# A change to a kernel

A Trainium2 kernel in raw Bass. Each change is traced through the code before it is run; then its result is given, and at the end why.

## The inputs

From the reference program:

~~~python
kernel_name = 'mk_flamingo_gated_d1_seqx_r8_f01f62'
~~~

The reference program's inputs, by name, type and shape:

~~~text
x: float32 [4, 256, 256]
fside_BxS2xS2_0: float32 [4, 256, 256]
ctx_1024: float32 [4, 256, 128]
g_xattn: float32 [1]
g_ffn: float32 [1]
L0_ffn_expert_wealth: float32 [8]
L0_ffn_conf_W: float32 [8, 256]
L0_ffn_conf_b: float32 [8]
L0_ffn_base_gate: float32 [256, 896]
L0_ffn_base_up: float32 [256, 896]
L0_ffn_base_down: float32 [896, 256]
L0_ffn_gate_A: float32 [8, 256, 64]
L0_ffn_gate_B: float32 [8, 64, 896]
L0_ffn_up_A: float32 [8, 256, 64]
L0_ffn_up_B: float32 [8, 64, 896]
L0_ffn_down_A: float32 [8, 896, 64]
L0_ffn_down_B: float32 [8, 64, 256]
~~~

## The kernel

This version passes the check below. Parts that the changes do not touch are left out, as marked.

~~~python
from contextlib import ExitStack
import concourse.bass as bass
from concourse import mybir
ALU = mybir.AluOpType
ACT = mybir.ActivationFunctionType
F32 = mybir.dt.float32
F32R = mybir.dt.float32r
I32 = mybir.dt.int32
U32 = mybir.dt.uint32
BF16 = mybir.dt.bfloat16
AX_X = mybir.AxisListType.X
P = 128
EPS = 1e-6
LN_EPS = 1e-5
QMAX = 127.0
ROUND = 1.5 * 2.0 ** 23
BIG = 3.0e38
GE = 2
def pair_tiles(pairs, groups):
    return (pairs + groups * (P - 1)) // P
def products_of(m):
    def split_product(outs, hi, lo, whi, wlo, first, last):
        n = len(outs)
        for i in range(n):
            m.matmul(outs[i], hi, whi[i], start=first, stop=False, skip_group_check=True)
        for i in range(n):
            m.matmul(outs[i], hi, wlo[i], start=False, stop=False, skip_group_check=True)
        for i in range(n):
            ins = m.matmul(outs[i], lo, whi[i], start=False, stop=last, skip_group_check=True)
        return ins
    return split_product
def build(nc, x, fside, ctxw, g_xattn, g_ffn, wealth, conf_W, conf_b,
          base_gate, base_up, base_down, gate_A, gate_B, up_A, up_B, down_A, down_B, xn, gun, yg, out):
    NB, S, H = x.shape
    I2 = ctxw.shape[2]
    E, _, R = gate_A.shape
    I = base_gate.shape[1]
    ER = E * R
    SCALING = 16.0 / 64.0
    TB = S // P
    NT = NB * TB
    HC, EC, IC = H // P, ER // P, I // P
    IH = I // 2
    K = 2
    NG = K * NT
    PAIRS = NG * P
    G = E // GE
    GR = GE * R
    PT = pair_tiles(PAIRS, G)
    assert yg.shape[0] == PAIRS + PT * P and GR == P and NG * P == 2 * NB * S
    assert PT % 2 == 1
    assert TB == 2 and HC == 2 and I2 == P and ER == 512 and IH <= 512 and fside.shape[1] == S
    stack = ExitStack()
    with stack:
        def sem(name):
            return stack.enter_context(nc.semaphore(name))
        def sb(name, shape, dt=F32, scope=stack):
            return scope.enter_context(nc.sbuf_tensor(name, shape, dt))
        def ps(name, shape, dt=F32, scope=stack):
            return scope.enter_context(nc.psum_tensor(name, shape, dt))
# ... lines 61 to 71 left out
        RING, RW = 4, 512
# ... lines 73 to 80 left out
        base_scope = ExitStack()
        Wbase_hi = sb("Wbase_hi", [P, 2, HC, I], F32R, base_scope)
        Wbase_lo = sb("Wbase_lo", [P, 2, HC, I], F32R, base_scope)
        part1 = ExitStack()
        with part1:
            def s1(name, shape, dt=F32):
                return sb(name, shape, dt, part1)
# ... lines 88 to 157 left out
            with quant:
                sb("x2_rows", [P, 2, NB, H], F32, quant)
                x2T_hi = sb("x2T_hi", [P, NB, HC, S], F32R, quant)
                x2T_lo = sb("x2T_lo", [P, NB, HC, S], F32R, quant)
                brow = sb("brow", [P, 2, 2, I], F32, quant)
                early = ExitStack()
                with early:
# ... lines 165 to 168 left out
            def s2(name, shape, dt=F32):
                return sb(name, shape, dt, part2)
# ... lines 171 to 186 left out
        base_scope.close()
        bin_scope = ExitStack()
        with bin_scope:
            bin_ = sb("bin", [P, 2, 2, I], F32, bin_scope)
        part3 = ExitStack()
        with part3:
            yr = sb("yr", [P, K, NT, H], F32, part3)
        psum = ExitStack()
        with psum:
            A = [ps(f"bank{i}", [P, 512], F32, psum) for i in range(8)]
        X2 = [A[3], A[4], A[5], A[7]]
        psum = ExitStack()
        with psum:
            Ab = [ps(f"bankb{i}", [P, 1024], BF16, psum) for i in range(8)]
        psum = ExitStack()
        with psum:
            pG = ps("pG", [P, 2, 512], F32, psum)
            pU = ps("pU", [P, 2, 512], F32, psum)
            pT = ps("pT", [P, 2, 512], F32, psum)
            pY = ps("pY", [P, 512], F32, psum)
            pX = ps("pX", [P, 512], F32, psum)
        d_c, d_small = sem("d_c"), sem("d_small")
        d_x, d_w = [sem(f"d_x{b}") for b in range(NB)], [sem(f"d_w{b}") for b in range(NB)]
        d_xn = sem("d_xn")
        d_raw = [sem(f"d_raw{i}") for i in range(RING)]
        s_ident, s_identb, s_ones, s_tiebreak = sem("s_ident"), sem("s_identb"), sem("s_ones"), sem("s_tiebreak")
        s_whi, s_wlo = sem("s_whi"), sem("s_wlo")
        s_stat, s_var, s_std, s_rstd, s_xn = sem("s_stat"), sem("s_var"), sem("s_std"), sem("s_rstd"), sem("s_xn")
        s_wT, s_xT1, s_cT, s_aT = sem("s_wT"), sem("s_xT1"), sem("s_cT"), sem("s_aT")
        s_wamax, s_xamax, s_camax = sem("s_wamax"), sem("s_xamax"), sem("s_camax")
        s_ratio, s_sq, s_srs = sem("s_ratio"), sem("s_sq"), sem("s_srs")
        s_diag, s_bc, s_smooth, s_am1, s_inv1 = sem("s_diag"), sem("s_bc"), sem("s_smooth"), sem("s_am1"), sem("s_inv1")
        s_scaled, s_clip, s_q1i, s_q1Tp, s_q1T = sem("s_scaled"), sem("s_clip"), sem("s_q1i"), sem("s_q1Tp"), sem("s_q1T")
        s_diagw, s_wbc, s_wrow, s_mm1, s_deq1 = sem("s_diagw"), sem("s_wbc"), sem("s_wrow"), sem("s_mm1"), sem("s_deq1")
        s_sg, s_a = sem("s_sg"), sem("s_a")
        s_ratio2, s_sq2, s_srs2 = sem("s_ratio2"), sem("s_sq2"), sem("s_srs2")
        s_diag2, s_bc2, s_inv2 = sem("s_diag2"), sem("s_bc2"), sem("s_inv2")
        s_scaled2, s_clip2, s_q2i, s_q2Tp, s_q2T = sem("s_scaled2"), sem("s_clip2"), sem("s_q2i"), sem("s_q2Tp"), sem("s_q2T")
        s_diagc, s_cbc, s_crow, s_mm2, s_deq2, s_x1 = sem("s_diagc"), sem("s_cbc"), sem("s_crow"), sem("s_mm2"), sem("s_deq2"), sem("s_x1")
        s_gate, s_sc2g = sem("s_gate"), sem("s_sc2g")
        s_bg, s_bu, s_bgc, s_buc = sem("s_bg"), sem("s_bu"), sem("s_bgc"), sem("s_buc")
        d_bn = [sem("d_bn0"), sem("d_bn1")]
        s_var2, s_std2, s_x2 = sem("s_var2"), sem("s_std2"), sem("s_x2")
        s_x2Tp, s_x2hi, s_x2lo, s_cWTp, s_cWT = sem("s_x2Tp"), sem("s_x2hi"), sem("s_x2lo"), sem("s_cWTp"), sem("s_cWT")
        s_confT, s_confTc, s_conf = sem("s_confT"), sem("s_confTc"), sem("s_conf")
        s_logit, s_sig, s_dif, s_share = sem("s_logit"), sem("s_sig"), sem("s_dif"), sem("s_share")
        s_zero, s_warm, s_rounder = sem("s_zero"), sem("s_warm"), sem("s_rounder")
        s_before, s_onesb, s_iota = sem("s_before"), sem("s_onesb"), sem("s_iota")
        s_before0 = sem("s_before0")
        s_pickb, s_rank, s_atrow, s_attrib, s_sorted, s_plan = (sem("s_pickb"), sem("s_rank"), sem("s_atrow"), sem("s_attrib"),
                                                               sem("s_sorted"), sem("s_plan"))
        d_xin, d_y = sem("d_xin"), sem("d_y")
        d_bin = [sem("d_bin0"), sem("d_bin1")]
        s_gadd, s_uadd = sem("s_gadd"), sem("s_uadd")
        s_direct = sem("s_direct")
        s_xT, s_xhi, s_xlo = sem("s_xT"), sem("s_xhi"), sem("s_xlo")
        s_A, s_xac, s_xaT, s_xahi, s_xalo = sem("s_A"), sem("s_xac"), sem("s_xaT"), sem("s_xahi"), sem("s_xalo")
        s_g, s_u, s_silu, s_h = sem("s_g"), sem("s_u"), sem("s_silu"), sem("s_h")
        s_hT, s_hhi, s_hlo = sem("s_hT"), sem("s_hhi"), sem("s_hlo")
        s_Wd = sem("s_Wd")
        s_down, s_zc, s_zT, s_zhi, s_zlo, s_y, s_yc = (sem("s_down"), sem("s_zc"), sem("s_zT"), sem("s_zhi"), sem("s_zlo"),
                                                       sem("s_y"), sem("s_yc"))
        d_rows = [[sem(f"d_rows{b}_{k}") for k in range(K)] for b in range(NB)]
        s_out1, s_second, d_out = sem("s_out1"), sem("s_second"), sem("d_out")
        s_sum = [sem(f"s_sum{b}") for b in range(NB)]
        chunks = []
        def view(n):
            return raw[:, n % RING, :]
        def add(moves, hi, lo, width):
            chunks.append((moves, hi, lo, width))
        def add_rows(source, hi, lo):
            for i in range(2):
                cols = slice(i * IH, (i + 1) * IH)
                add([(view(len(chunks))[:, 0:IH], source[:, cols])], hi[:, cols], lo[:, cols], IH)
        for gu, w in enumerate((base_gate, base_up)):
            for c in range(HC):
                add_rows(w[c * P:(c + 1) * P, :], Wbase_hi[:, gu, c, :], Wbase_lo[:, gu, c, :])
        for c in range(HC):
            for gu, w in enumerate((gate_A, up_A)):
                add([(view(len(chunks)).rearrange("p (e r) -> p e r", e=E), w[:, c * P:(c + 1) * P, :].rearrange("e h r -> h e r"))],
                    WA_hi[:, c, gu].rearrange("p g r -> p (g r)"), WA_lo[:, c, gu].rearrange("p g r -> p (g r)"), ER)
        CH_A = len(chunks)
        for gu, w in enumerate((gate_B, up_B)):
            for g in range(G):
                add_rows(w[GE * g:GE * (g + 1)].rearrange("e r i -> (e r) i"), WB_hi[:, gu, g, :], WB_lo[:, gu, g, :])
        CH_B = len(chunks)
        for c in range(IC):
            add([(view(len(chunks)).rearrange("p (e r) -> p e r", e=E), down_A[:, c * P:(c + 1) * P, :].rearrange("e i r -> i e r"))],
                WdA_hi[:, c].rearrange("p g r -> p (g r)"), WdA_lo[:, c].rearrange("p g r -> p (g r)"), ER)
        CH_DA = len(chunks)
        for g in range(0, G, 2):
            add([(view(len(chunks)).rearrange("p (g h) -> p g h", g=2), down_B[GE * g:GE * (g + 2)].rearrange("(g a) r h -> (a r) g h", a=GE))],
                WdB_hi[:, g:g + 2, :].rearrange("p g h -> p (g h)"), WdB_lo[:, g:g + 2, :].rearrange("p g h -> p (g h)"), 2 * H)
        CH_1 = len(chunks)
        for c0 in range(0, IC, 2):
            c1 = min(c0 + 2, IC)
            w = (c1 - c0) * H
            add([(view(len(chunks))[:, 0:w].rearrange("p (c h) -> p c h", h=H),
                  base_down[c0 * P:c1 * P, :].rearrange("(c p) h -> p c h", p=P))],
                Wd_hi[:, c0:c1, 0:H], Wd_lo[:, c0:c1, 0:H], w)
        NCH = len(chunks)
        landed = []
        for n in range(NCH):
            landed.append((landed[n - RING] if n >= RING else 0) + 16 * len(chunks[n][0]))
        PRE = NT - 2
        def results(b, k):
            g0 = (k * NT + TB * b) * P
            return yg[g0:g0 + TB * P, :].rearrange("(t p) h -> p t h", p=P)
        def factors_bank(b, w):
            return A[4] if b == 0 and w == 1 else A[b]
        block = stack.enter_context(nc.Block())
        @block.sync
        def _(sp):
            xv = x.rearrange("b (j p) h -> p (b j) h", p=P)
            for b in range(NB):
                sp.dma_start(xs_all[:, 2 * b:2 * b + 2, :], xv[:, 2 * b:2 * b + 2, :]).then_inc(d_x[b], 16)
            for n, (moves, _, _, _) in enumerate(chunks):
                if n >= RING:
                    sp.wait_ge(s_wlo, n - RING + 1)
                for dst, src in moves:
                    sp.dma_start(dst, src).then_inc(d_raw[n % RING], 16)
            sp.wait_ge(d_y, 16 * PT)
            for b in range(NB):
                for k in range(K):
                    sp.dma_start(yr[:, k, TB * b:TB * (b + 1), :], results(b, k)).then_inc(d_rows[b][k], 16)
            ov = out.rearrange("b (j p) h -> b p j h", p=P)
            for b in range(NB):
                sp.wait_ge(s_sum[b], 1)
                sp.dma_start(ov[b], xs_all[:, TB * b:TB * (b + 1), :]).then_inc(d_out, 16)
            sp.wait_ge(d_out, 16 * NB)
        @block.gpsimd
        def _(pool):
            g = nc.gpsimd
            g.memset(ident[:, :], 0.0).then_inc(s_zero, 1)
            g.memset(ones[:, :], 1.0).then_inc(s_ones, 1)
            pool.wait_ge(s_zero, 1)
            g.affine_select(out=ident[:, :], in_=ident[:, :], compare_op=ALU.not_equal, fill=1.0, base=0,
                            pattern=[[-1, P]], channel_multiplier=1).then_inc(s_ident, 1)
            pool.wait_ge(s_ident, 1)
            g.tensor_copy(identb[:, :], ident[:, :]).then_inc(s_identb, 1)
            g.memset(before[:, :], 1.0).then_inc(s_before0, 1)
            pool.wait_ge(s_before0, 1)
            g.affine_select(out=before[:, :], in_=before[:, :], compare_op=ALU.is_ge, fill=0.0, base=-1,
                            pattern=[[1, P]], channel_multiplier=-1).then_inc(s_before, 1)
            pool.wait_ge(s_before, 1)
            g.tensor_copy(beforeb[:, :], before[:, :]).then_inc(s_before, 1)
            g.memset(onesb[:, :], 1.0).then_inc(s_onesb, 1)
            for i, value in enumerate((ROUND, -ROUND)):
                g.memset(rounder[:, i:i + 1], value).then_inc(s_rounder, 1)
            for e in range(E):
# ... lines 337 to 340 left out
            def split_lo(n):
                _, hi, lo, width = chunks[n]
                src = raw[:, n % RING, 0:width]
                if n >= CH_1:
                    src = src.rearrange("p (c h) -> p c h", h=H)
                pool.wait_ge(s_whi, n + 1)
                g.tensor_tensor(lo, src, hi, ALU.subtract).then_inc(s_wlo, 1)
            lo_done = [0]
            def lo(count):
                for _ in range(count):
                    split_lo(lo_done[0])
                    lo_done[0] += 1
            def spread(n, factors):
                return (diag[:, 0:n, :], ident[:, :].unsqueeze(1).to_broadcast([P, n, P]), factors.unsqueeze(2).to_broadcast([P, n, P]),
                        ALU.mult)
# ... lines 356 to 364 left out
            for b in range(NB):
                pool.wait_ge(s_inv1, b + 1)
                if b == 0:
                    pool.wait_ge(s_bc, 2 * NB)
                else:
                    pool.wait_ge(s_wbc, b)
                g.tensor_tensor(*spread(2, sc1[:, b, 2:4])).then_inc(s_diagw, 1)
# ... lines 372 to 383 left out
            for b in range(NB):
                pool.wait_ge(s_inv2, b + 1)
                if b == 0:
                    pool.wait_ge(s_bc2, NB)
                else:
                    pool.wait_ge(s_cbc, b)
                g.tensor_tensor(*spread(2, sc2[:, b, 2:4])).then_inc(s_diagc, 1)
                lo(1)
            lo(CH_1 - lo_done[0])
            def gather(j):
                if j:
                    pool.wait_ge(s_xT, j)
                g.indirect_dma_start(out=xin[:, :], out_offset=None, in_=xn,
                                     in_offset=bass.IndirectOffsetOnAxis(ap=tok[:, j:j + 1], axis=0)).then_inc(d_xin, 16)
            def gather_base(j):
                if j >= 3:
                    pool.wait_ge(s_gadd, j - 1)
                    pool.wait_ge(s_uadd, j - 1)
                g.indirect_dma_start(out=bin_[:, j % 2].rearrange("p a i -> p (a i)"), out_offset=None, in_=gun,
                                     in_offset=bass.IndirectOffsetOnAxis(ap=tok[:, j:j + 1], axis=0)).then_inc(d_bin[j % 2], 16)
            def scatter(j):
                pool.wait_ge(s_yc, j + 1)
                g.indirect_dma_start(out=yg, out_offset=bass.IndirectOffsetOnAxis(ap=dest[:, j:j + 1], axis=0),
                                     in_=yb[:, :], in_offset=None).then_inc(d_y, 16)
# ... lines 408 to 426 left out
            for b in range(0, NB, 2):
                pool.wait_ge(s_out1, TB * (b + 1))
                pool.wait_ge(s_second, b // 2 + 1)
                bt = slice(TB * b, TB * (b + 1))
                g.tensor_tensor(xs_all[:, bt, :], xs_all[:, bt, :], yr[:, 1, bt, :], ALU.add).then_inc(s_sum[b], 1)
        @block.scalar
        def _(act):
# ... lines 434 to 445 left out
            def split(count, end=CH_1):
                for _ in range(count):
                    if done[0] >= end:
                        break
                    n = done[0]
                    _, hi, _, width = chunks[n]
                    src = raw[:, n % RING, 0:width]
                    if n >= CH_1:
                        src = src.rearrange("p (c h) -> p c h", h=H)
                    act.wait_ge(d_raw[n % RING], landed[n])
                    a.copy(hi, src).then_inc(s_whi, 1)
                    done[0] += 1
            done = [0]
# ... lines 459 to 463 left out
            split(4)
            def integers(b, clip, read, made, to, frm):
                act.wait_ge(clip, b + 1)
                if b >= 2:
                    act.wait_ge(read, b - 1)
                a.activation(to, frm, ACT.Identity, bias=rounder[:, 1:2]).then_inc(made, 1)
            def row_copy(b, made, used, copied):
                act.wait_ge(made, b + 1)
                if b >= 2:
                    act.wait_ge(used, b - 1)
                a.copy(wrow[:, b % 2, :], A[6 + b % 2][:, 0:S]).then_inc(copied, 1)
            act.wait_ge(s_rounder, 2)
            a.activation(warm[:, :], ones[:, 0:1], ACT.Silu).then_inc(s_warm, 1)
# ... lines 477 to 493 left out
                a.activation(hq[:, b % 2, :, 0:I2], hq[:, b % 2, :, 0:I2], ACT.Silu).then_inc(s_sg, 1)
            act.wait_ge(d_small, 80)
            a.activation(gates[:, :], gin[:, :], ACT.Tanh).then_inc(s_gate, 1)
            split(3)
            act.wait_ge(s_ratio2, 1)
            a.activation(s_rs2[:, 1], tmp4[:, :], ACT.Sqrt).then_inc(s_sq2, 1)
            for step in range(NB + 2):
                if step < NB:
                    for i in range(4):
                        act.wait_ge(s_inv2, step + 1)
                        a.activation(q2[:, step, i, :], q2[:, step, i, :], ACT.Identity, scale=inv2[:, step, i:i + 1],
                                     bias=rounder[:, 0:1]).then_inc(s_scaled2, 1)
                b = step - 1
                if 0 <= b < NB:
                    integers(b, s_clip2, s_q2Tp, s_q2i, q2i[:, b % 2], q2[:, b])
                b = step - 2
                if 0 <= b < NB:
                    act.wait_ge(s_q2Tp, b + 1)
                    if b >= 2:
                        act.wait_ge(s_mm2, b - 1)
                    a.copy(q2T[:, b % 2], Ab[b % 2][:, 0:2 * S].rearrange("p (a s) -> p a s", a=2)).then_inc(s_q2T, 1)
                    row_copy(b, s_cbc, s_deq2, s_crow)
                    if b < 2:
                        split(2)
            def x2_hi(b):
                act.wait_ge(s_x2Tp, b + 1)
                a.dma_start(xn[b * S:(b + 1) * S, :].rearrange("(t p) h -> p t h", p=P), q1[:, 0:2, b, :]).then_inc(d_xn, 16)
                a.copy(x2T_hi[:, b].rearrange("p c s -> p (c s)"), X2[b][:, :]).then_inc(s_x2hi, 1)
            act.wait_ge(s_q2i, NB)
            for b in range(NB):
                act.wait_ge(s_var2, b + 1)
                a.activation(rstd2[:, TB * b:TB * (b + 1)], mv2[:, TB * b:TB * (b + 1), 1], ACT.Sqrt).then_inc(s_std2, 1)
                if b >= 1:
                    x2_hi(b - 1)
                split(2)
            def base_out(t):
                for gu, (made, copied, pp) in enumerate(((s_bg, s_bgc, pG), (s_bu, s_buc, pU))):
                    act.wait_ge(made, t + 1)
                    if t >= 2 and gu == 0:
                        act.wait_ge(d_bn[t % 2], 16 * (t // 2))
                    elif t == 0 and gu == 0:
                        act.wait_ge(s_x1, NB)
                    a.copy(brow[:, t % 2, gu].rearrange("p (a i) -> p a i", a=2), pp[:, :, 0:IH]).then_inc(copied, 1)
                act.wait_ge(s_bgc, t + 1)
                act.wait_ge(s_buc, t + 1)
                a.dma_start(gun[t * P:(t + 1) * P, :], brow[:, t % 2].rearrange("p a i -> p (a i)")).then_inc(d_bn[t % 2], 16)
            x2_hi(NB - 1)
            base_out(0)
            for b in range(NB):
                act.wait_ge(s_confT, b + 1)
                a.copy(confT[:, b, :], A[6 - b % 2][0:E, 0:S]).then_inc(s_confTc, 1)
            act.wait_ge(s_logit, 1)
            a.activation(bids[:, :, :], bids[:, :, :], ACT.Sigmoid).then_inc(s_sig, 1)
            split(2)
            base_out(1)
            split(2)
            base_out(2)
            act.wait_ge(s_dif, 1)
            a.activation(share[:, 0, :], dif[:, :], ACT.Sigmoid).then_inc(s_share, 1)
            a.activation(share[:, 1, :], dif[:, :], ACT.Sigmoid, scale=-1.0).then_inc(s_share, 1)
            for t in range(3, PRE):
                split(3)
                base_out(t)
            split(CH_1)
            act.wait_ge(s_plan, 1)
            act.wait_ge(d_xn, 16 * NB)
            act.wait_ge(s_share, 3)
            def x_hi(j):
                act.wait_ge(s_xT, j + 1)
                if not (isinstance(j, int) and j == 0):
                    act.wait_ge(s_A, j)
                if isinstance(j, int) and j == 1:
                    act.wait_ge(s_direct, 1)
                a.copy(xT_hi[:, :, :].rearrange("p c q -> p (c q)"), pX[:, 0:H]).then_inc(s_xhi, 1)
            def xa_hi(j, first=False):
                act.wait_ge(s_xaT, j + 1)
                if not first:
                    act.wait_ge(s_u, j)
                a.copy(xaT_hi[:, :, :].rearrange("p a q -> p (a q)"), pX[:, H:H + 2 * P]).then_inc(s_xahi, 1)
            def group(j):
                src = gid[0:1, j:j + 1] if isinstance(j, int) else gid[0:1, bass.ds(j, 1)]
                return act.value_load(src, min_val=0, max_val=G - 1)
            def down_A_group(j, i, g):
                if isinstance(j, int) and j == 0:
                    act.wait_ge(s_wlo, CH_DA)
                else:
                    act.wait_ge(s_down, j)
                to, w = ((Wd_hi, WdA_hi), (Wd_lo, WdA_lo))[i]
                a.copy(to[:, :, H:H + GR], w[:, :, bass.ds(g, 1), :].rearrange("p c a r -> p c (a r)")).then_inc(s_Wd, 1)
            def silu(j):
                act.wait_ge(s_gadd, j + 1)
                a.activation(gb[:, :], gb[:, :], ACT.Silu).then_inc(s_silu, 1)
            def h_hi(j, first=False):
                act.wait_ge(s_hT, j + 1)
                if not first:
                    act.wait_ge(s_down, j)
                a.copy(hT_hi[:, :, :].rearrange("p c q -> p (c q)"),
                       pT[:, :, :].rearrange("p a q -> p (a q)")[:, 0:I]).then_inc(s_hhi, 1)
            def z_hi(j, first=False):
                act.wait_ge(s_zT, j + 1)
                if not first:
                    act.wait_ge(s_y, j)
                a.copy(zT_hi[:, :], pX[:, 0:P]).then_inc(s_zhi, 1)
            def tile(j, back2=True, back3=True, last=False):
                g = group(j - 1)
                h_hi(j - 1, not back2)
                if back2:
                    z_hi(j - 2, not back3)
                down_A_group(j - 1, 0, g)
                down_A_group(j - 1, 1, g)
                if not last:
                    x_hi(j + 1)
                silu(j)
                if not last:
                    xa_hi(j + 1)
# ... lines 609 to 636 left out
        def _(dve):
# ... lines 638 to 640 left out
            def link(ins):
                ins.then_inc(s_chain, 1)
                chains[0] += 1
                dve.wait_ge(s_chain, chains[0])
# ... lines 645 to 650 left out
            link(ins)
            v.tensor_scalar(mv[:, :, 1], mv[:, :, 1], LN_EPS, None, ALU.add).then_inc(s_var, 1)
            for b in range(NB):
                dve.wait_ge(s_wT, b + 1)
# ... lines 655 to 682 left out
            def smooth(b):
                dve.wait_ge(s_xn, NT)
                dve.wait_ge(d_w[b], 16)
                for w in range(2):
                    dve.wait_ge(s_bc, 2 * b + 1 + w if b == 0 else 2 * b + 2)
                    qv = q1[:, 2 * w:2 * w + 2, b, :]
                    v.tensor_tensor(qv, qv, factors_bank(b, w)[:, w * H:(w + 1) * H].unsqueeze(1).to_broadcast([P, 2, H]), ALU.mult).then_inc(s_smooth, 1)
                dve.wait_ge(s_smooth, 2 * b + 2)
                v.tensor_reduce(am1[:, b, :], q1[:, :, b, :], AX_X, ALU.max, apply_absolute_value=True).then_inc(s_am1, 1)
                dve.wait_ge(s_am1, b + 1)
                scales(am1[:, b, :], inv1[:, b, :], sc1[:, b, :], s_inv1, b)
            def scales(am, inv, sc, s_inv, b):
                link(v.tensor_scalar(am, am, EPS, None, ALU.max))
                v.tensor_scalar(sc, am, 1.0 / QMAX, None, ALU.mult)
                link(v.reciprocal(inv, am))
                v.tensor_scalar(inv, inv, QMAX, None, ALU.mult).then_inc(s_inv, 1)
            def clip1(b):
                dve.wait_ge(s_scaled, 4 * b + 4)
                qf = q1[:, :, b, :]
                v.tensor_scalar(qf, qf, ROUND + QMAX, ROUND - QMAX, ALU.min, ALU.max).then_inc(s_clip, 1)
            def q1T_copy(b):
                dve.wait_ge(s_q1Tp, b + 1)
                if b >= 2:
                    dve.wait_ge(s_mm1, b - 1)
                v.tensor_copy(q1T[:, b % 2].rearrange("p a c s -> p (a c s)"), Ab[b % 2][:, :]).then_inc(s_q1T, 1)
            def deq1(b):
                dve.wait_ge(s_mm1, b + 1)
                dve.wait_ge(s_wrow, b + 1)
                if b >= 2:
                    dve.wait_ge(s_a, b - 1)
                for j in range(TB):
                    ins = v.scalar_tensor_tensor(out=hq[:, b % 2, j, :], in0=A[4 + b % 2][:, j * S:(j + 1) * S],
                                                 scalar=sc1[:, b, j:j + 1], in1=wrow[:, b % 2, :], op0=ALU.mult, op1=ALU.mult)
                ins.then_inc(s_deq1, 1)
# ... lines 717 to 736 left out
            def smooth2(b):
                dve.wait_ge(s_bc2, b + 1)
                dve.wait_ge(d_c, 16 * NB)
                link(v.tensor_tensor(q2[:, b].rearrange("p (w j) q -> p w j q", w=2), q2[:, b].rearrange("p (w j) q -> p w j q", w=2),
                                     A[b][:, 0:2 * I2].rearrange("p (w q) -> p w q", w=2).unsqueeze(2).to_broadcast([P, 2, 2, I2]),
                                     ALU.mult))
                link(v.tensor_reduce(am2[:, b, :], q2[:, b], AX_X, ALU.max, apply_absolute_value=True))
                scales(am2[:, b, :], inv2[:, b, :], sc2[:, b, :], s_inv2, b)
                dve.wait_ge(s_inv2, b + 1)
                v.tensor_scalar(sc2g[:, b, :], sc2[:, b, 0:2], gates[:, 0:1], None, ALU.mult).then_inc(s_sc2g, 1)
            dve.wait_ge(s_a, NB)
            dve.wait_ge(s_gate, 1)
            def clip2(b):
                dve.wait_ge(s_scaled2, 4 * b + 4)
                qf = q2[:, b].rearrange("p i h -> p (i h)")
                v.tensor_scalar(qf, qf, ROUND + QMAX, ROUND - QMAX, ALU.min, ALU.max).then_inc(s_clip2, 1)
            def x1_norm(b):
                dve.wait_ge(s_std2, b + 1)
                rs = rstd2[:, TB * b:TB * (b + 1)]
                link(v.reciprocal(rs, rs))
                for t in range(TB * b, TB * (b + 1)):
                    v.tensor_scalar(q1[:, t % TB, t // TB, :], xs_all[:, t, :], mv2[:, t, 0:1], rstd2[:, t:t + 1],
                                    ALU.subtract, ALU.mult).then_inc(s_x2, 1)
            def x2_lo(b):
                dve.wait_ge(s_x2hi, b + 1)
                v.tensor_tensor(x2T_lo[:, b].rearrange("p c s -> p (c s)"), X2[b][:, :],
                                x2T_hi[:, b].rearrange("p c s -> p (c s)"), ALU.subtract).then_inc(s_x2lo, 1)
            def x1_rows(b):
                dve.wait_ge(s_mm2, b + 1)
# ... lines 766 to 772 left out
                xv_ = xs_all[:, 2 * b:2 * b + 2, :]
                v.tensor_tensor(xv_, xv_, hq[:, b % 2], ALU.add).then_inc(s_x1, 1)
                dve.wait_ge(s_x1, b + 1)
                for t in range(TB * b, TB * (b + 1)):
# ... lines 777 to 781 left out
                vs = mv2[:, TB * b:TB * (b + 1), 1]
                v.tensor_scalar(vs, vs, LN_EPS, None, ALU.add).then_inc(s_var2, 1)
            for step in range(NB + 5):
                if step < NB:
# ... lines 786 to 799 left out
            def row(r):
                return rows[:, r, :].unsqueeze(1).to_broadcast([P, NT, E])
            def per_tile(ap):
                return ap.unsqueeze(2).to_broadcast([P, NT, E])
            dve.wait_ge(s_conf, 1)
            dve.wait_ge(d_small, 80)
            v.tensor_tensor(bids[:, :, :], A[4][:, 0:NT * E].rearrange("p (t e) -> p t e", t=NT), row(0), ALU.add).then_inc(s_logit, 1)
            dve.wait_ge(s_sig, 1)
            dve.wait_ge(s_tiebreak, E)
            tiebreak_b = tiebreak[:, :].unsqueeze(1).to_broadcast([P, NT, E])
            link(v.tensor_tensor(bids[:, :, :], bids[:, :, :], row(1), ALU.mult))
            for k in range(K):
# ... lines 812 to 816 left out
                if k == 0:
                    link(v.scalar_tensor_tensor(out=bids[:, :, :], in0=pick[:, k], scalar=-BIG, in1=bids[:, :, :],
                                                op0=ALU.mult, op1=ALU.add))
                else:
                    v.tensor_tensor(dif[:, :], best[:, 0, :], best[:, 1, :], ALU.subtract).then_inc(s_dif, 1)
            pick_ = pick[:, :, :, :].rearrange("p k t (g a) -> p (k t) g a", a=GE)
            link(v.tensor_reduce(gp[:, :, :], pick_, AX_X, ALU.add))
            v.tensor_copy(pickb[:, :, :], gp[:, :, :]).then_inc(s_pickb, 1)
            v.tensor_reduce(par[:, :], pick_[:, :, :, 1], AX_X, ALU.add)
            dve.wait_ge(s_iota, 3)
            v.tensor_copy(fcol[:, :], icol[:, :])
            v.tensor_copy(frow[:, :], irow[:, :])
            v.tensor_copy(fpad[:, :], ipad[:, :])
            link(v.memset(csum[:, :, :], 0.0))
            dve.wait_ge(s_rank, 1)
            CNT = NG * G
            def floor_of(out_, in_, plus):
                link(v.tensor_scalar(out_, in_, 1.0 / P, plus - 0.5 + 0.5 / P, ALU.mult, ALU.add))
                link(v.tensor_scalar(out_, out_, ROUND, ROUND, ALU.add, ALU.subtract))
            floor_of(tiles_g[:, :], A[7][:, CNT:CNT + G], 1.0 - 1.0 / P)
            link(v.tensor_copy(csum[:, 0, G:2 * G], tiles_g[:, :]))
            for i, d in enumerate((1, 2)):
                link(v.tensor_tensor(csum[:, i + 1, G:2 * G], csum[:, i, G:2 * G], csum[:, i, G - d:2 * G - d], ALU.add))
            ends = csum[:, 2, G:2 * G]
            link(v.tensor_tensor(start_g[:, :], ends, tiles_g[:, :], ALU.subtract))
            link(v.scalar_tensor_tensor(out=place[:, :, :], in0=start_g[:, :].unsqueeze(1).to_broadcast([P, NG, G]), scalar=float(P),
                                        in1=A[7][:, 0:CNT].rearrange("p (g e) -> p g e", g=NG), op0=ALU.mult, op1=ALU.add))
            link(v.tensor_tensor(place[:, :, :], place[:, :, :], gp[:, :, :], ALU.mult))
            link(v.tensor_reduce(placef[:, :], place[:, :, :], AX_X, ALU.add))
            floor_of(ptile[:, :], placef[:, :], 0.0)
            link(v.scalar_tensor_tensor(out=prow[:, :], in0=ptile[:, :], scalar=-float(P), in1=placef[:, :], op0=ALU.mult, op1=ALU.add))
            v.tensor_tensor(atrow[:, :, :], prow[:, :].unsqueeze(2).to_broadcast([P, NG, P]),
                            fcol[:, :].unsqueeze(1).to_broadcast([P, NG, P]), ALU.is_equal).then_inc(s_atrow, 1)
            link(v.tensor_tensor(attile[:, :, :], ptile[:, :].unsqueeze(2).to_broadcast([P, NG, PT]),
                                 fcol[:, 0:PT].unsqueeze(1).to_broadcast([P, NG, PT]), ALU.is_equal))
            v.tensor_tensor(attrib[:, :, 0, :], attile[:, :, :], fcol[:, 0:NG].unsqueeze(2).to_broadcast([P, NG, PT]), ALU.mult)
            v.tensor_scalar(attrib[:, :, 1, :], attile[:, :, :], frow[:, :], None, ALU.mult)
            v.tensor_tensor(attrib[:, :, 2, :], attile[:, :, :], par[:, :].unsqueeze(2).to_broadcast([P, NG, PT]), ALU.mult)
            v.tensor_copy(attrib[:, :, 3, :], attile[:, :, :]).then_inc(s_attrib, 1)
            link(v.tensor_tensor(past[:, :, :], fcol[0:1, 0:PT].unsqueeze(2).to_broadcast([1, PT, G]),
                                 ends[0:1].unsqueeze(1).to_broadcast([1, PT, G]), ALU.is_ge))
            link(v.tensor_reduce(gidf[:, :], past[:, :, :], AX_X, ALU.add))
            link(v.tensor_scalar(gidf[:, :], gidf[:, :], float(G - 1), None, ALU.min))
            v.tensor_copy(gid[:, :], gidf[:, :])
            dve.wait_ge(s_sorted, 1)
            link(v.tensor_copy(sorted_[:, :, :], A[6][:, 0:4 * PT].rearrange("p (a j) -> p a j", a=4)))
            v.tensor_scalar(mask[:, :, 1], sorted_[:, 2, :], SCALING, None, ALU.mult)
            v.tensor_scalar(mask[:, :, 0], sorted_[:, 2, :], -SCALING, SCALING, ALU.mult, ALU.add)
            link(v.scalar_tensor_tensor(out=destf[:, :], in0=sorted_[:, 0, :], scalar=float(P), in1=sorted_[:, 1, :],
                                        op0=ALU.mult, op1=ALU.add))
            link(v.tensor_tensor(sorted_[:, 3, :], sorted_[:, 3, :], fpad[:, :], ALU.mult))
            link(v.tensor_tensor(destf[:, :], destf[:, :], fpad[:, :], ALU.add))
            link(v.tensor_tensor(destf[:, :], destf[:, :], sorted_[:, 3, :], ALU.subtract))
            link(v.tensor_copy(dest[:, :], destf[:, :]))
            v.tensor_scalar(tok[:, :], dest[:, :], NT * P - 1, None, ALU.bitwise_and).then_inc(s_plan, 1)
            dve.wait_ge(s_share, 2)
            v.tensor_scalar(share[:, :, :], share[:, :, :], gates[:, 1:2], None, ALU.mult).then_inc(s_share, 1)
            dve.wait_ge(s_plan, 1)
            dve.wait_ge(s_share, 3)
            dve.wait_ge(d_xn, 16 * NB)
            def x_lo(j):
                dve.wait_ge(s_xhi, j + 1)
                v.tensor_tensor(xT_lo[:, :, :].rearrange("p c q -> p (c q)"), pX[:, 0:H],
                                xT_hi[:, :, :].rearrange("p c q -> p (c q)"), ALU.subtract).then_inc(s_xlo, 1)
            def mask_of(j, a):
                m_ = mask[:, j, :] if isinstance(j, int) else mask[:, bass.ds(j, 1), :].rearrange("p a e -> p (a e)")
                if a == 1:
                    return m_.unsqueeze(2).to_broadcast([P, GE, R])
                return m_.unsqueeze(1).unsqueeze(3).to_broadcast([P, a, GE, R])
            def xa_mask(j, first=False):
                dve.wait_ge(s_A, j + 1)
                if not first:
                    dve.wait_ge(s_xaT, j)
                v.tensor_tensor(xa[:, :, :, :], pX[:, H:2 * H].rearrange("p (a e r) -> p a e r", a=2, e=GE), mask_of(j, 2),
                                ALU.mult).then_inc(s_xac, 1)
            def z_mask(j, first=False):
                dve.wait_ge(s_down, j + 1)
                if not first:
                    dve.wait_ge(s_zT, j)
                v.tensor_tensor(zb[:, :, :], pY[:, H:H + GR].rearrange("p (e r) -> p e r", e=GE), mask_of(j, 1),
                                ALU.mult).then_inc(s_zc, 1)
            def xa_lo(j):
                dve.wait_ge(s_xahi, j + 1)
                v.tensor_tensor(xaT_lo[:, :, :].rearrange("p a q -> p (a q)"), pX[:, H:H + 2 * P],
                                xaT_hi[:, :, :].rearrange("p a q -> p (a q)"), ALU.subtract).then_inc(s_xalo, 1)
            def halves(ap):
                return ap.rearrange("p (a i) -> p a i", a=2)
            def g_add(j, slot, first=False):
                dve.wait_ge(s_g, j + 1)
                if first:
                    v.tensor_copy(halves(gb[:, :]), pG[:, :, 0:IH]).then_inc(s_gadd, 1)
                    return
                dve.wait_ge(d_bin[slot], 8 * j + (0, 8)[slot])
                dve.wait_ge(s_h, j)
                v.tensor_tensor(halves(gb[:, :]), pG[:, :, 0:IH], halves(bin_[:, slot, 0, :]), ALU.add).then_inc(s_gadd, 1)
            def u_add(j, slot, first=False):
                dve.wait_ge(s_u, j + 1)
                if first:
                    v.tensor_copy(halves(hbuf[:, :]), pU[:, :, 0:IH]).then_inc(s_uadd, 1)
                    return
                dve.wait_ge(s_hT, j)
                v.tensor_tensor(halves(hbuf[:, :]), pU[:, :, 0:IH], halves(bin_[:, slot, 1, :]), ALU.add).then_inc(s_uadd, 1)
            def h_mul(j):
                dve.wait_ge(s_silu, j + 1)
                dve.wait_ge(s_uadd, j + 1)
                v.tensor_tensor(hbuf[:, :], hbuf[:, :], gb[:, :], ALU.mult).then_inc(s_h, 1)
            def h_lo(j):
                dve.wait_ge(s_hhi, j + 1)
                v.tensor_tensor(hT_lo[:, :, :].rearrange("p c q -> p (c q)"),
                                pT[:, :, :].rearrange("p a q -> p (a q)")[:, 0:I],
                                hT_hi[:, :, :].rearrange("p c q -> p (c q)"), ALU.subtract).then_inc(s_hlo, 1)
            def z_lo(j):
                dve.wait_ge(s_zhi, j + 1)
                v.tensor_tensor(zT_lo[:, :], pX[:, 0:P], zT_hi[:, :], ALU.subtract).then_inc(s_zlo, 1)
            def y_copy(j, first=False):
                dve.wait_ge(s_y, j + 1)
                if not first:
                    dve.wait_ge(d_y, 16 * j)
                v.tensor_copy(yb[:, :], pY[:, 0:H]).then_inc(s_yc, 1)
# ... lines 936 to 974 left out
            for b in range(NB):
                dve.wait_ge(d_rows[b][0], 16)
                for t in range(TB * b, TB * (b + 1)):
                    v.scalar_tensor_tensor(out=xs_all[:, t, :], in0=yr[:, 0, t, :], scalar=share[:, 0, t:t + 1],
                                           in1=xs_all[:, t, :], op0=ALU.mult, op1=ALU.add).then_inc(s_out1, 1)
                if b % 2:
                    dve.wait_ge(d_rows[b][1], 16)
                    for t in range(TB * b, TB * (b + 1)):
                        dve.wait_ge(s_out1, t + 1)
                        ins = v.scalar_tensor_tensor(out=xs_all[:, t, :], in0=yr[:, 1, t, :], scalar=share[:, 1, t:t + 1],
                                                     in1=xs_all[:, t, :], op0=ALU.mult, op1=ALU.add)
                    ins.then_inc(s_sum[b], 1)
        @block.tensor
        def _(pe):
# ... lines 989 to 1018 left out
            def products1(b):
                pe.wait_ge(s_q1T, b + 1)
                if b >= 2:
                    pe.wait_ge(s_deq1, b - 1)
                for j in range(TB):
                    for c in range(HC):
                        ins = m.matmul(A[4 + b % 2][:, j * S:(j + 1) * S], q1T[:, b % 2, 0, c, j * P:(j + 1) * P],
                                       q1T[:, b % 2, 1, c, :], start=(c == 0), stop=(c == HC - 1))
                ins.then_inc(s_mm1, 1)
# ... lines 1028 to 1054 left out
            def products2(b):
                pe.wait_ge(s_q2T, b + 1)
                if b >= 2:
                    pe.wait_ge(s_deq2, b - 1)
                for j in range(TB):
                    ins = m.matmul(A[4 + b % 2][:, j * H:(j + 1) * H], q2T[:, b % 2, 0, j * P:(j + 1) * P], q2T[:, b % 2, 1, :],
                                   start=True, stop=True)
                ins.then_inc(s_mm2, 1)
            for b in range(NB):
                pe.wait_ge(s_q2i, b + 1)
                if b >= 2:
                    pe.wait_ge(s_q2T, b - 1)
                for i in range(4):
                    ins = m.transpose(Ab[b % 2][:, i * P:(i + 1) * P], q2i[:, b % 2, i, :], identb[:, :])
                ins.then_inc(s_q2Tp, 1)
                if b >= 1:
                    products2(b - 1)
                pe.wait_ge(s_diagc, b + 1)
                if b >= 2:
                    pe.wait_ge(s_crow, b - 1)
                m.matmul(A[6 + b % 2][:, 0:S], ones[:, :], diag[:, 0:2, :].rearrange("p a q -> p (a q)"), start=True, stop=True).then_inc(s_cbc, 1)
            products2(NB - 1)
            pe.wait_ge(d_small, 80)
            pe.wait_ge(s_inv2, NB)
            for c in range(HC):
                ins = m.transpose(A[2][:, c * E:(c + 1) * E], cW[:, c * P:(c + 1) * P], ident[0:E, 0:E])
            ins.then_inc(s_cWTp, 1)
            split_product = products_of(m)
            def logits(b):
                if b >= 2:
                    pe.wait_ge(s_confTc, b - 1)
                else:
                    pe.wait_ge(s_cWT, 1)
                for c in range(HC):
                    ins = split_product([A[6 - b % 2][0:E, 0:S]], cWT_hi[:, c, :], cWT_lo[:, c, :],
                                        [x2T_hi[:, b, c, :]], [x2T_lo[:, b, c, :]], c == 0, c == HC - 1)
                ins.then_inc(s_confT, 1)
            def x2_T(b):
                if b == 3:
                    pe.wait_ge(s_crow, NB)
                elif b >= 1:
                    pe.wait_ge(s_deq2, NB - 2 + b)
                pe.wait_ge(s_x2, TB * (b + 1))
                for c in range(HC):
                    for j in range(TB):
                        ins = m.transpose(X2[b][:, c * S + j * P:c * S + (j + 1) * P], q1[:, j, b, c * P:(c + 1) * P], ident[:, :])
                ins.then_inc(s_x2Tp, 1)
            def base_product(gu, c, x_hi, x_lo, last):
                pp = (pG, pU)[gu]
                return split_product([pp[:, i, 0:IH] for i in range(2)], x_hi, x_lo,
                                     [Wbase_hi[:, gu, c, i * IH:(i + 1) * IH] for i in range(2)],
                                     [Wbase_lo[:, gu, c, i * IH:(i + 1) * IH] for i in range(2)], c == 0, last)
            def base(t):
                b, q = t // TB, slice((t % TB) * P, (t % TB + 1) * P)
                for gu, (made, copied) in enumerate(((s_bg, s_bgc), (s_bu, s_buc))):
                    if t >= 1:
                        pe.wait_ge(copied, t)
                    for c in range(HC):
                        if t == 0:
                            pe.wait_ge(s_wlo, 2 * (gu * HC + c + 1))
                        ins = base_product(gu, c, x2T_hi[:, b, c, q], x2T_lo[:, b, c, q], c == HC - 1)
                    ins.then_inc(made, 1)
            for b in range(NB):
                x2_T(b)
            pe.wait_ge(s_q2T, NB)
            pe.wait_ge(s_cWT, 1)
            pe.wait_ge(s_x2lo, 1)
            base(0)
            for b in range(NB):
                pe.wait_ge(s_x2lo, max(b + 1, 3) if b % 2 else b + 1)
                logits(b)
            pe.wait_ge(s_confTc, NB)
            for t in range(NT):
                q = (t % TB) * P
                ins = m.transpose(A[4][:, t * E:(t + 1) * E], confT[:, t // TB, q:q + P], ident[0:E, 0:E])
            ins.then_inc(s_conf, 1)
            base(1)
            pe.wait_ge(s_pickb, 1)
            pe.wait_ge(s_before, 2)
            pe.wait_ge(s_onesb, 1)
            CNT = NG * G
            pf = pickb[:, :, :].rearrange("p g e -> p (g e)")
            m.matmul(A[7][:, 0:CNT], beforeb[:, :], pf, start=True, stop=True)
            for d in range(1, NG):
                m.matmul(A[7][:, d * G:CNT], onesb[:, :], pf[:, 0:CNT - d * G], start=False, stop=True, skip_group_check=True)
            for g in range(NG):
                ins = m.matmul(A[7][:, CNT:CNT + G], onesb[:, :], pickb[:, g, :], start=False, stop=(g == NG - 1), skip_group_check=True)
            ins.then_inc(s_rank, 1)
            base(2)
            base(3)
            pe.wait_ge(s_atrow, 1)
            pe.wait_ge(s_attrib, 1)
            for g in range(NG):
                ins = m.matmul(A[6][:, 0:4 * PT], atrow[:, g, :], attrib[:, g].rearrange("p a j -> p (a j)"),
                               start=(g == 0), stop=(g == NG - 1))
            ins.then_inc(s_sorted, 1)
            for t in range(4, PRE):
                base(t)
            pe.wait_ge(s_plan, 1)
            def group(j):
                src = gid[0:1, j:j + 1] if isinstance(j, int) else gid[0:1, bass.ds(j, 1)]
                return pe.value_load(src, min_val=0, max_val=G - 1)
            def x_T(j):
                pe.wait_ge(d_xin, 16 * (j + 1))
                for c in range(HC):
                    ins = m.transpose(pX[:, c * P:(c + 1) * P], xin[:, c * P:(c + 1) * P], ident[:, :])
                ins.then_inc(s_xT, 1)
            def project_A(j, e):
                pe.wait_ge(s_xlo, j + 1)
                for c in range(HC):
                    wsl = [w[:, c, :, bass.ds(e, 1), :].rearrange("p a g r -> p a (g r)") for w in (WA_hi, WA_lo)]
                    ins = split_product([pX[:, H:2 * H].rearrange("p (a r) -> p a r", a=2)], xT_hi[:, c, :], xT_lo[:, c, :],
                                        [wsl[0]], [wsl[1]], c == 0, c == HC - 1)
                ins.then_inc(s_A, 1)
            def xa_T(j):
                pe.wait_ge(s_xac, j + 1)
                for gu in range(2):
                    ins = m.transpose(pX[:, H + gu * P:H + (gu + 1) * P], xa[:, gu].rearrange("p e r -> p (e r)"), ident[:, :])
                ins.then_inc(s_xaT, 1)
            def expand_B(j, gu, halves_, e, first=False):
                if halves_[0] == 0:
                    if gu == 0:
                        pe.wait_ge(s_xalo, j + 1)
                    if first:
                        pe.wait_ge(s_wlo, CH_B)
                    else:
                        pe.wait_ge((s_gadd, s_uadd)[gu], j)
                pp = (pG, pU)[gu]
                for i in halves_:
                    wsl = [w[:, gu, bass.ds(e, 1), i * IH:(i + 1) * IH].rearrange("p a w -> p (a w)") for w in (WB_hi, WB_lo)]
                    ins = split_product([pp[:, i, 0:IH]], xaT_hi[:, gu, :], xaT_lo[:, gu, :], [wsl[0]], [wsl[1]], not first, True)
                if i == 1:
                    ins.then_inc((s_g, s_u)[gu], 1)
            def h_T(j, first=False):
                pe.wait_ge(s_h, j + 1)
                if not first:
                    pe.wait_ge(s_hlo, j)
                for c in range(IC):
                    ins = m.transpose(pT[:, c // 4, (c % 4) * P:(c % 4 + 1) * P], hbuf[:, c * P:(c + 1) * P], ident[:, :])
                ins.then_inc(s_hT, 1)
            def down_products(j, chunks_, first=False):
                if chunks_[0] == 0:
                    pe.wait_ge(s_hlo, j + 1)
                    pe.wait_ge(s_Wd, 2 * (j + 1))
                    if first:
                        pe.wait_ge(s_wlo, NCH)
                    else:
                        pe.wait_ge(s_yc, j)
                        pe.wait_ge(s_zc, j)
# ... lines 1204 to 1208 left out
            def z_T(j):
                pe.wait_ge(s_zc, j + 1)
                m.transpose(pX[:, 0:P], zb[:, :, :].rearrange("p e r -> p (e r)"), ident[:, :]).then_inc(s_zT, 1)
            def down_B_products(j, e):
                pe.wait_ge(s_zlo, j + 1)
                wsl = [w[:, bass.ds(e, 1), :].rearrange("p a w -> p (a w)") for w in (WdB_hi, WdB_lo)]
                split_product([pY[:, 0:H]], zT_hi[:, :], zT_lo[:, :], [wsl[0]], [wsl[1]], False, True).then_inc(s_y, 1)
# ... lines 1216 to 1236 left out
            base(PRE)
            pe.wait_ge(s_wlo, CH_A)
            project_A(0, group(0))
            base(PRE + 1)
            xa_T(0)
            for gu, copied in enumerate((s_bgc, s_buc)):
                pe.wait_ge(copied, NT)
                for c in range(HC):
                    ins = base_product(gu, c, xT_hi[:, c, :], xT_lo[:, c, :], False)
            ins.then_inc(s_direct, 1)
            pe.wait_ge(s_xalo, 1)
# ... lines 1248 to 1266 left out
_INS = ['x', 'fside_BxS2xS2_0', 'ctx_1024', 'g_xattn', 'g_ffn', 'L0_ffn_expert_wealth', 'L0_ffn_conf_W', 'L0_ffn_conf_b',
        'L0_ffn_base_gate', 'L0_ffn_base_up', 'L0_ffn_base_down', 'L0_ffn_gate_A', 'L0_ffn_gate_B', 'L0_ffn_up_A',
        'L0_ffn_up_B', 'L0_ffn_down_A', 'L0_ffn_down_B']
def kernel(**inputs):
# ... lines 1271 to 1276 left out
    for name in _INS:
        a = _np.ascontiguousarray(inputs[name])
        arrays[f"in_{name}_dram"] = a
        args.append(nc.dram_tensor(f"in_{name}_dram", a.shape, _mybir.dt.from_np(a.dtype), kind="ExternalInput").ap())
    shape = inputs['x'].shape
    tokens, pairs = shape[0] * shape[1], 2 * shape[0] * shape[1]
    tiles = pair_tiles(pairs, inputs['L0_ffn_gate_A'].shape[0] // GE)
    for name, rows, cols in (("normed", tokens, shape[2]), ("base_products", tokens, 2 * inputs['L0_ffn_base_gate'].shape[1]),
                             ("results", pairs + 128 * tiles, shape[2])):
        args.append(nc.dram_tensor(name, [rows, cols], _mybir.dt.float32, kind="Internal").ap())
    args.append(nc.dram_tensor("out_0_dram", shape, _mybir.dt.from_np(_np.dtype('float32')), kind="ExternalOutput").ap())
# ... lines 1288 to 1291 left out
~~~

## The check

Each version is built for the chip and then run in the instruction-level simulator with its race detector on. The run must end, and the outputs must be finite and agree with the reference within bounds. A version can fail by a data race, a semaphore race, a deadlock, NaN or inf, wrong values, a read of memory that it has not written, or a refusal by the build. The simulator fills memory that was never written with NaN and refuses most reads of bytes that still belong to an earlier tile.

## Change 1, to the kernel above

~~~diff
--- before.py
+++ after.py
@@ -226,6 +226,7 @@
         s_gate, s_sc2g = sem("s_gate"), sem("s_sc2g")
         s_bg, s_bu, s_bgc, s_buc = sem("s_bg"), sem("s_bu"), sem("s_bgc"), sem("s_buc")
         d_bn = [sem("d_bn0"), sem("d_bn1")]
+        s_half = sem("s_half")
         s_var2, s_std2, s_x2 = sem("s_var2"), sem("s_std2"), sem("s_x2")
         s_x2Tp, s_x2hi, s_x2lo, s_cWTp, s_cWT = sem("s_x2Tp"), sem("s_x2hi"), sem("s_x2lo"), sem("s_cWTp"), sem("s_cWT")
         s_confT, s_confTc, s_conf = sem("s_confT"), sem("s_confTc"), sem("s_conf")
@@ -289,6 +290,7 @@
         for n in range(NCH):
             landed.append((landed[n - RING] if n >= RING else 0) + 16 * len(chunks[n][0]))
         PRE = NT - 2
+        SPLIT_T = 3
         def results(b, k):
             g0 = (k * NT + TB * b) * P
             return yg[g0:g0 + TB * P, :].rearrange("(t p) h -> p t h", p=P)
@@ -533,7 +535,8 @@
                         act.wait_ge(d_bn[t % 2], 16 * (t // 2))
                     elif t == 0 and gu == 0:
                         act.wait_ge(s_x1, NB)
-                    a.copy(brow[:, t % 2, gu].rearrange("p (a i) -> p a i", a=2), pp[:, :, 0:IH]).then_inc(copied, 1)
+                    a.copy(brow[:, t % 2, gu].rearrange("p (a i) -> p a i", a=2), pp[:, :, 0:IH]).then_inc(
+                        s_half if t == SPLIT_T and gu == 0 else copied, 1)
                 act.wait_ge(s_bgc, t + 1)
                 act.wait_ge(s_buc, t + 1)
                 a.dma_start(gun[t * P:(t + 1) * P, :], brow[:, t % 2].rearrange("p a i -> p (a i)")).then_inc(d_bn[t % 2], 16)
@@ -858,6 +861,9 @@
             link(v.tensor_reduce(gidf[:, :], past[:, :, :], AX_X, ALU.add))
             link(v.tensor_scalar(gidf[:, :], gidf[:, :], float(G - 1), None, ALU.min))
             v.tensor_copy(gid[:, :], gidf[:, :])
+            dve.wait_ge(s_half, 1)
+            over = brow[:, SPLIT_T % 2, 0].rearrange("p (a i) -> p a i", a=2)
+            v.tensor_tensor(over, over, pU[:, :, 0:IH], ALU.add).then_inc(s_bgc, 1)
             dve.wait_ge(s_sorted, 1)
             link(v.tensor_copy(sorted_[:, :, :], A[6][:, 0:4 * PT].rearrange("p (a j) -> p a j", a=4)))
             v.tensor_scalar(mask[:, :, 1], sorted_[:, 2, :], SCALING, None, ALU.mult)
@@ -1104,11 +1110,27 @@
                 return split_product([pp[:, i, 0:IH] for i in range(2)], x_hi, x_lo,
                                      [Wbase_hi[:, gu, c, i * IH:(i + 1) * IH] for i in range(2)],
                                      [Wbase_lo[:, gu, c, i * IH:(i + 1) * IH] for i in range(2)], c == 0, last)
+            def row_halves(b, q):
+                for c in range(HC):
+                    xh, xl = x2T_hi[:, b, c, q], x2T_lo[:, b, c, q]
+                    for n, (x_, w_) in enumerate(((xh, Wbase_hi), (xh, Wbase_lo), (xl, Wbase_hi))):
+                        for i in range(2):
+                            for half, to in enumerate((pG, pU)):
+                                part = slice(half * P // 2, (half + 1) * P // 2)
+                                ins = m.matmul(to[:, i, 0:IH], x_[part, :], w_[part, 0, c, i * IH:(i + 1) * IH],
+                                               start=(c == 0 and n == 0), stop=(c == HC - 1 and n == 2))
+                ins.then_inc(s_bg, 1)
             def base(t):
                 b, q = t // TB, slice((t % TB) * P, (t % TB + 1) * P)
                 for gu, (made, copied) in enumerate(((s_bg, s_bgc), (s_bu, s_buc))):
                     if t >= 1:
                         pe.wait_ge(copied, t)
+                    if t == SPLIT_T and gu == 0:
+                        pe.wait_ge(s_buc, t)
+                        row_halves(b, q)
+                        continue
+                    if t == SPLIT_T:
+                        pe.wait_ge(s_bgc, t + 1)
                     for c in range(HC):
                         if t == 0:
                             pe.wait_ge(s_wlo, 2 * (gu * HC + c + 1))
~~~

### Trace

1. Hunks in order.
 - Hunk 1 adds semaphore `s_half`.
 - Hunk 2 adds the constant `SPLIT_T = 3`.
 - Hunk 3: in `base_out(3)`, the gate copy into `brow[:, 1, 0]` increments `s_half` instead of `s_bgc`.
 - Hunk 4: the Vector queue, after the `gid` copy, waits `s_half >= 1`, adds `pU[:, :, 0:IH]` into `brow[:, 1, 0]`, and increments `s_bgc`.
 - Hunk 5 adds `row_halves`, with 64-row products into `pG` and `pU`, and routes `base(3)` gate through it. Extra waits are on `s_buc` and `s_bgc`.

2. Sizes and banks. `X2` has four entries and `NG * P == 2 * NB * S`. `s_before` and the layout fit NB = 4, TB = 2, NT = 8, PRE = 6. `base(3)` is called once on the PE, before the `s_atrow` wait. `base_out(3)` is the first trip of `for t in range(3, PRE)`. `pG` is banks 0-1, `pU` 2-3, `pT` 4-5, `pY` 6 and `pX` 7. The printed names take two waits of `d_bn` plus about 150 other semaphores, so one more remains below the 256 on the core, of which some are reserved.

3. Does `row_halves` compute the gate product? For c = 0, 1 and n = 0, 1, 2 the pairs are hi·hi, hi·lo and lo·hi, the same three as `split_product`. `half` 0 takes partitions 0:64 into `pG`, `half` 1 takes 64:128 into `pU`. The weight index is `w_[part, 0, c, ...]`, and gu = 0 is the gate. With IH columns in each of two banks, `pG + pU` is the full contraction over 128 rows and both c. Only the fp32 summation order differs.

4. Flags. `start` is true at c = 0, n = 0 only, once for each of the four banks. First trips: `pG[0]` start, `pU[0]` start, `pG[1]` start, `pU[1]` start. A middle trip (c = 0, n = 2) has neither flag; the last (c = 1, n = 2) has stop for each bank. Could one start clear another group's bits? Each of the four groups owns a whole bank, and the zero region is one bank, so no. Omitting `skip_group_check` leaves four groups open, one per bank, each opened and closed properly. The earlier products in these banks ended with `stop=last` true.

5. Row tiles. Partitions 0:64 and 64:128 are different row tiles and can run at once. The Trainium skill's PSUM page says two TensorE writes from different row tiles of one tiling mode into one bank × quadrant raise a collision. Does any bank receive both halves? `for half, to in enumerate((pG, pU))` ties half 0 to banks 0-1 and half 1 to banks 2-3 for every n and c, so no bank is shared. Both operands of each product start at the same partition, 0 or 64, and the output starts at 0 with 128 rows. These starts are legal tile positions. The operands stay F32R in SBUF.

6. Earlier full-height products and readers. Before `row_halves`, the PE waits `s_bgc >= 3` and `s_buc >= 3`. Those are the copies of t = 2 out of `pG` and `pU`, which themselves followed completed products. So both the old data and the old writers are finished. The second wait is the one that `pU` newly needs, and it is there.

7. Completion. `s_bg` is raised only by the last product, which goes to `pU[1]`. Does that cover the `pG` writes from the other row tile? The Trainium skill's TensorE page states that matmuls, tiled ones included, complete in program order and that one increment on the last is sound. Thus `s_bg >= 4` covers all four banks.

8. Readers of the halves. The ACT queue waits `s_bg >= 4`, waits `d_bn[1] >= 16` for the DMA of t = 1, copies `pG` to `brow` and raises `s_half`. The Vector queue waits `s_half >= 1`, then reads `brow` and `pU`. Through ACT's wait on `s_bg`, that read also follows the PE writes to `pU`. It takes one PSUM input and one SBUF input, and its fp32 output goes to SBUF, in place at the same addresses: legal. Shapes are `[P, 2, IH]` on both sides.

9. Overwrites afterwards. `base(3)` up product writes `pU`. It is preceded by `pe.wait_ge(copied, t)` with `s_buc >= 3` and then `s_bgc >= 4`, raised by the Vector add once it has read `pU`. `base(4)` gate writes `pG` after the same value 4. The ACT copy of `pG` is earlier in that chain. No bank is touched by two engines at once.

10. The outgoing DMA. ACT waits `s_bgc >= 4` and `s_buc >= 4` before `gun` row block 3 leaves, so the completed sum is what goes. `base_out(5)` waits `d_bn[1] >= 32` before slot 1 is overwritten. The Vector add is inside that interval. Later tensors that may overlay `brow` must already follow the later `base_out` calls.

11. Could different increments meet an `s_bgc` wait? ACT gives 1, 2, 3 for t = 0, 1, 2. The Vector gives 4, and only after `s_half`, which ACT raises after those three. ACT's fifth increment comes after its own wait for `s_bgc >= 4`. All increments are therefore ordered; every value has one source. The final `pe.wait_ge(copied, NT)` still sees 8.

12. Cycle check. The PE in `base(3)` up needs the Vector add. The Vector, before that add, needs `s_rank`, raised by the PE before `base(2)`, and `s_iota`, `s_tiebreak`, `s_pickb` work from earlier. It does not wait for `s_sorted` until after the add, and `s_sorted` follows `base(3)`. The add needs `base_out(3)` gate on ACT. ACT before it needs `base_out(2)`, then `s_dif`, which the Vector raises before `s_rank` is awaited, then `split(3)`. That split needs loads and Pool `lo` steps, which follow `s_whi`. Pool lines 337-340 and 356-364, where `s_iota` is presumably raised, are left out. No printed line makes Pool wait on anything after `base(3)`. The chain ends.

13. Neighbours on the Vector queue. `gid` is written just before and read only after `s_plan`. The add does not touch it. `brow` is bound in the quant scope before the blocks and is visible. The `s_sorted` wait merely comes later. `A[6]` is not written by the new products.

14. Inputs of `row_halves`. `x2T_hi` and `x2T_lo` for b = 1 were awaited by `logits` through `s_x2lo`, which reaches 4 before `base(1)`. `Wbase_hi/lo` were awaited through `s_wlo` up to 8 in `base(0)`. Their overlays (`bin_`, `yr`) are used later.

15. Forecast. The riskiest new access is the Vector read of `pU` between two PE uses. `dve.wait_ge(s_half, 1)` closes it before, and `pe.wait_ge(s_bgc, t + 1)` after. The remaining doubts are the builder's treatment of 64-row F32R products and the unseen Pool lines. Nothing printed leads to a failure, so a pass is expected.

Verdict before the run: it passes the check (chance of passing: 85 in 100).

### Result

The version passed the check. It also gave the right result on a Trainium2 chip.

## Why change 1 passed

A near version failed with a data race:

~~~text
PsumBankConflict: PSUM bank conflict (core 0): PE WRITE(pU) and the earlier PE WRITE(pU) both use PSUM bank 2, partitions 0-31, and nothing orders them: the earlier instruction is PE instruction #160 and engine PE is only synchronized with PE instructions through #150. PSUM collision: two Tensor Engine matmuls from different row tiles (stationary operands at SBUF partitions 64 and 0, tiling mode 64x128) write the same PSUM bank quadrant (partitions 0-127 and 0-127) without ordering. The PE array runs different row tiles of one tiling mode concurrently; on trn2 this is NRT error 1004 (PSUM_COLLISION) at 4 or more fp32 columns per matmul and silently wrong sums at 1-2 columns.
[cut]
~~~

From that version to this one (the hunks that bear on the fault; 2 others are left out):

~~~diff
--- before.py
+++ after.py
@@ -534,5 +536,6 @@
                     elif t == 0 and gu == 0:
                         act.wait_ge(s_x1, NB)
-                    a.copy(brow[:, t % 2, gu].rearrange("p (a i) -> p a i", a=2), pp[:, :, 0:IH]).then_inc(copied, 1)
+                    a.copy(brow[:, t % 2, gu].rearrange("p (a i) -> p a i", a=2), pp[:, :, 0:IH]).then_inc(
+                        s_half if t == SPLIT_T and gu == 0 else copied, 1)
                 act.wait_ge(s_bgc, t + 1)
                 act.wait_ge(s_buc, t + 1)
@@ -859,4 +862,7 @@
             link(v.tensor_scalar(gidf[:, :], gidf[:, :], float(G - 1), None, ALU.min))
             v.tensor_copy(gid[:, :], gidf[:, :])
+            dve.wait_ge(s_half, 1)
+            over = brow[:, SPLIT_T % 2, 0].rearrange("p (a i) -> p a i", a=2)
+            v.tensor_tensor(over, over, pU[:, :, 0:IH], ALU.add).then_inc(s_bgc, 1)
             dve.wait_ge(s_sorted, 1)
             link(v.tensor_copy(sorted_[:, :, :], A[6][:, 0:4 * PT].rearrange("p (a j) -> p a j", a=4)))
@@ -1105,25 +1111,30 @@
                                      [Wbase_hi[:, gu, c, i * IH:(i + 1) * IH] for i in range(2)],
                                      [Wbase_lo[:, gu, c, i * IH:(i + 1) * IH] for i in range(2)], c == 0, last)
+            def row_halves(b, q):
+                for c in range(HC):
+                    xh, xl = x2T_hi[:, b, c, q], x2T_lo[:, b, c, q]
+                    for n, (x_, w_) in enumerate(((xh, Wbase_hi), (xh, Wbase_lo), (xl, Wbase_hi))):
+                        for i in range(2):
+                            for half, to in enumerate((pG, pU)):
+                                part = slice(half * P // 2, (half + 1) * P // 2)
+                                ins = m.matmul(to[:, i, 0:IH], x_[part, :], w_[part, 0, c, i * IH:(i + 1) * IH],
+                                               start=(c == 0 and n == 0), stop=(c == HC - 1 and n == 2))
+                ins.then_inc(s_bg, 1)
             def base(t):
                 b, q = t // TB, slice((t % TB) * P, (t % TB + 1) * P)
-                if t >= 1:
-                    pe.wait_ge(s_bgc, t)
-                    pe.wait_ge(s_buc, t)
-                for c in range(HC):
-                    if t == 0:
-                        pe.wait_ge(s_wlo, 2 * (HC + c + 1))
-                    xh, xl = x2T_hi[:, b, c, q], x2T_lo[:, b, c, q]
-                    for n, (x_, w_) in enumerate(((xh, Wbase_hi), (xh, Wbase_lo), (xl, Wbase_hi))):
-                        for low in (0, 1):
-                            for i in range(2):
-                                cols = slice(i * IH, (i + 1) * IH)
-                                for half in (0, 1):
-                                    gu = (half + low) % 2
-                                    rows_ = slice(half * 64, half * 64 + 64)
-                                    ins = m.matmul((pG, pU)[gu][:, i, 0:IH], x_[rows_, :], w_[rows_, gu, c, cols],
-                                                   start=(c == 0 and n == 0 and low == 0), stop=(c == HC - 1 and n == 2 and low == 1),
-                                                   skip_group_check=True)
-                                    if c == HC - 1 and n == 2 and low == 1 and i == 1:
-                                        ins.then_inc((s_bg, s_bu)[gu], 1)
+                for gu, (made, copied) in enumerate(((s_bg, s_bgc), (s_bu, s_buc))):
+                    if t >= 1:
+                        pe.wait_ge(copied, t)
+                    if t == SPLIT_T and gu == 0:
+                        pe.wait_ge(s_buc, t)
+                        row_halves(b, q)
+                        continue
+                    if t == SPLIT_T:
+                        pe.wait_ge(s_bgc, t + 1)
+                    for c in range(HC):
+                        if t == 0:
+                            pe.wait_ge(s_wlo, 2 * (gu * HC + c + 1))
+                        ins = base_product(gu, c, x2T_hi[:, b, c, q], x2T_lo[:, b, c, q], c == HC - 1)
+                    ins.then_inc(made, 1)
             for b in range(NB):
                 x2_T(b)
~~~

The rule comes from the skill's PSUM page and the message: two TensorE writes from different row tiles of one tiling mode must not reach one PSUM bank quadrant unordered. The place at risk is `row_halves`, whose operands sit at partitions 0 and 64, so two row tiles are in use. `for half, to in enumerate((pG, pU))` keeps it right: for both `c`, all three `n` and both `i`, rows 0:64 go only to `pG` and rows 64:128 only to `pU`.

The near version chose `gu = (half + low) % 2`. With `low` 0, half 1 wrote `pU`. With `low` 1, half 0 wrote it too, and half 1 moved to `pG`. No wait stood between them. The message names exactly this: two writes to `pU` in bank 2, with stationary operands at partitions 64 and 0.

Each bank now holds only a half contraction, so the halves must be joined elsewhere. ACT copies `pG` after `s_bg` and raises `s_half`, and Vector then adds `pU` into `brow`. Before the products, `s_bgc` and `s_buc` at 3 free both old results. Afterwards `pe.wait_ge(s_bgc, t + 1)` holds the full-height up product off `pU` until the add has read it. Removing any of those waits: not run.

The trace in hindsight. The forecast was right. Step 5 decided it, and steps 6, 8 and 9 closed the reuse of `pU`.

Step 12 is false where it says "No printed line makes Pool wait on anything after base(3)": `scatter` waits on `s_yc` and the last Pool loop on `s_out1`. Those waits come later in the Pool queue, so its conclusion stands. Two slips change nothing: step 2 calls the two `d_bn` semaphores waits, and step 11 says "ACT's fifth increment" for the increment of `s_bgc` to 5, which is ACT's fourth, since Vector gives the 4.

Step 12 guesses where `s_iota` is raised, and step 10 assumes how overlays of `brow` are ordered; both rest on left-out lines.

The result settles step 15's doubt about 64-row F32R products: they built and passed, and gave the right result on the chip.

To carry over. When a contraction is split into row tiles at different SBUF start partitions, list the bank each tile writes on every loop trip, and check that no bank receives two tiles unordered. Then check that the partial sums are joined before their banks are written again.
